# A change to a kernel

A Trainium2 kernel in Tile for eight cores. Each change is traced through the code before it is run; then its result is given, and at the end why.

## The inputs

From the reference program:

~~~python
kernel_name = 'mk_sandwich_d1_jaxref_r8_95e8ee'
~~~

The reference program's inputs, by name, type and shape, before any split over the cores:

~~~text
L0_attn_hidden_size: bfloat16 [4, 512, 512]
L0_attn_Wq_c: bfloat16 [192, 512]
L0_attn_bq_c: bfloat16 [192]
L0_attn_Wq_up: bfloat16 [6144, 192]
L0_attn_bq_up: bfloat16 [6144]
L0_attn_Wkv_c: bfloat16 [128, 512]
L0_attn_bkv_c: bfloat16 [128]
L0_attn_Wkv_up: bfloat16 [8192, 64]
L0_attn_bkv_up: bfloat16 [8192]
L0_attn_Wo: bfloat16 [512, 128]
L0_attn_bo: bfloat16 [512]
L0_ffn_w1: bfloat16 [1376, 512]
L0_ffn_w2: bfloat16 [1376, 512]
L0_ffn_w3: bfloat16 [512, 1376]
~~~

## The kernel

This version passes the check below.

~~~python
import contextlib
import numpy as np
import concourse.bass as bass
import concourse.tile as tile
from concourse import mybir
from concourse.masks import make_identity
F32 = mybir.dt.float32
BF16 = mybir.dt.bfloat16
I16 = mybir.dt.int16
I32 = mybir.dt.int32
ALU = mybir.AluOpType
ACT = mybir.ActivationFunctionType
AX = mybir.AxisListType
NF4 = np.array([-1.0, -0.6961928009986877, -0.5250730514526367, -0.39491748809814453, -0.28444138169288635,
                -0.18477343022823334, -0.09105003625154495, 0.0, 0.07958029955625534, 0.16093020141124725,
                0.24611230194568634, 0.33791524171829224, 0.44070982933044434, 0.5626170039176941,
                0.7229568362236023, 1.0], dtype=np.float32)
XS, CS = 32000.0, 16384.0
BOUNDS = ((NF4[:-1] + NF4[1:]) * np.float32(0.5)).astype(np.float32)
STEPS = np.diff(np.rint(NF4.astype(np.float64) * CS))
EPS = 1e-5
SCALE = float(1.0 / np.sqrt(192.0))
ALL8 = ("core_a", "core_b", "hbm")
GROUP = [list(range(8))]
def input_shard_spec():
    return {
        "L0_attn_hidden_size": (("core_a", "core_b"), None, None),
        "L0_attn_Wq_up": (ALL8, None),
        "L0_attn_bq_up": (ALL8,),
        "L0_attn_Wkv_up": (ALL8, None),
        "L0_ffn_w1": (ALL8, None),
        "L0_ffn_w2": (ALL8, None),
        "L0_ffn_w3": (ALL8, None),
    }
def kernel(tc, ins, outs):
    nc = tc.nc
    x_in = ins["L0_attn_hidden_size"]
    wqc, bqc = ins["L0_attn_Wq_c"], ins["L0_attn_bq_c"]
    wqu, bqu = ins["L0_attn_Wq_up"], ins["L0_attn_bq_up"]
    wkc, bkc = ins["L0_attn_Wkv_c"], ins["L0_attn_bkv_c"]
    wku, bku = ins["L0_attn_Wkv_up"], ins["L0_attn_bkv_up"]
    wo, bo = ins["L0_attn_Wo"], ins["L0_attn_bo"]
    w1, w2, w3 = ins["L0_ffn_w1"], ins["L0_ffn_w2"], ins["L0_ffn_w3"]
    out = outs[0]
    with contextlib.ExitStack() as es:
        cst = es.enter_context(tc.sbuf_pool(name="cst", bufs=1))
        wk = es.enter_context(tc.sbuf_pool(name="wk", bufs=2))
        ps_s = es.enter_context(tc.psum_pool(name="ps_s", bufs=2))
        ps_q = es.enter_context(tc.psum_pool(name="ps_q", bufs=1))
        ps_v = es.enter_context(tc.psum_pool(name="ps_v", bufs=1))
        ps_m = es.enter_context(tc.psum_pool(name="ps_m", bufs=1))
        ps_o = es.enter_context(tc.psum_pool(name="ps_o", bufs=1))
        dr = es.enter_context(tc.tile_pool(name="dr", bufs=1, space=bass.MemoryType.DRAM))
        x_sb = cst.tile([128, 4, 512], BF16, name="x_sb")
        xv = x_in[0].rearrange("(t p) d -> p t d", p=128)
        nc.sync.dma_start(out=x_sb[:, 0:2, :], in_=xv[:, 0:2, :])
        wkk = cst.tile([128, 4, 64], BF16, name="wkk")
        wku_h = wku[:, :].rearrange("(h kv r) c -> kv r h c", h=4, kv=2)
        nc.scalar.dma_start(out=wkk[:], in_=wku_h[0])
        wqn = cst.tile([128, 4, 256], BF16, name="wqn")
        wqr = cst.tile([64, 4, 256], BF16, name="wqr")
        nc.vector.memset(wqn[:, :, 192:256], 0.0)
        nc.vector.memset(wqr[:, :, 192:256], 0.0)
        wqu_h = wqu[:, :].rearrange("(h r) c -> r h c", h=4)
        bqu_h = bqu[:].rearrange("(h r o) -> r h o", h=4, o=1)
        nc.sync.dma_start(out=x_sb[:, 2:4, :], in_=xv[:, 2:4, :])
        nc.scalar.dma_start(out=wqn[:, :, 0:192], in_=wqu_h[0:128])
        nc.scalar.dma_start(out=wqr[:, :, 0:192], in_=wqu_h[128:192])
        with nc.allow_non_contiguous_dma(reason="small bias columns"):
            nc.sync.dma_start(out=wqn[:, :, 192:193], in_=bqu_h[0:128])
            nc.sync.dma_start(out=wqr[:, :, 192:193], in_=bqu_h[128:192])
        wkc_sb = cst.tile([128, 512], BF16, name="wkc_sb")
        nc.sync.dma_start(out=wkc_sb[:], in_=wkc[:, :])
        wqc_sb = cst.tile([96, 2, 512], BF16, name="wqc_sb")
        nc.sync.dma_start(out=wqc_sb[:], in_=wqc[:, :].rearrange("(t p) d -> p t d", p=96))
        wa = cst.tile([128, 3, 512], BF16, name="wa")
        nc.vector.memset(wa[:, 2, :], 0.0)
        nc.sync.dma_start(out=wa[:, 0, :], in_=w1[0:128, :])
        nc.sync.dma_start(out=wa[:, 1, :], in_=w2[0:128, :])
        nc.sync.dma_start(out=wa[0:44, 2, :], in_=w1[128:172, :])
        nc.sync.dma_start(out=wa[44:88, 2, :], in_=w2[128:172, :])
        wvv = cst.tile([128, 4, 64], BF16, name="wvv")
        nc.sync.dma_start(out=wvv[:], in_=wku_h[1])
        wb = cst.tile([128, 704], BF16, name="wb")
        nc.vector.memset(wb[:, 640:704], 0.0)
        w3f = w3[:, :].flatten()
        nc.sync.dma_start(out=wb[:, 0:640], in_=w3f[0:81920].rearrange("(p f) -> p f", p=128))
        nc.sync.dma_start(out=wb[0:96, 640:704], in_=w3f[81920:88064].rearrange("(p f) -> p f", p=96))
        bv_sb = cst.tile([32, 128], BF16, name="bv_sb")
        nc.sync.dma_start(out=bv_sb[:], in_=bku[:].rearrange("(h r) -> h r", h=32)[:, 128:256])
        bo_sb = cst.tile([1, 512], BF16, name="bo_sb")
        nc.sync.dma_start(out=bo_sb[:], in_=bo[:].rearrange("(o r) -> o r", o=1))
        wo_sb = cst.tile([128, 4, 128], BF16, name="wo_sb")
        nc.sync.dma_start(out=wo_sb[:], in_=wo[:, :].rearrange("(t p) v -> p t v", p=128))
        ident = cst.tile([128, 128], BF16, name="ident")
        make_identity(nc, ident[:])
        bcol = cst.tile([128, 3], BF16, name="bcol")
        with nc.allow_non_contiguous_dma(reason="small bias columns"):
            nc.gpsimd.dma_start(out=bcol[:, 0:1], in_=bkc[:].rearrange("(p o) -> p o", o=1))
            nc.gpsimd.dma_start(out=bcol[:, 1:2], in_=bqc[0:128].rearrange("(p o) -> p o", o=1))
            nc.gpsimd.dma_start(out=bcol[0:64, 2:3], in_=bqc[128:192].rearrange("(p o) -> p o", o=1))
        own_pe = (nc.tensor.partition_id() % 2) * 256
        own_dve = (nc.vector.partition_id() % 2) * 2
        warm = cst.tile([128, 512], BF16, name="warm")
        nc.vector.memset(warm[:], 0.0)
        eps_t = cst.tile([128, 1], F32, name="eps_t")
        nc.vector.memset(eps_t[:], EPS)
        ones = cst.tile([32, 128], BF16, name="ones")
        nc.vector.memset(ones[:], 1.0)
        kva = cst.tile([128, 4, 65], BF16, name="kva")
        nc.vector.memset(kva[:, :, 64:65], 1.0)
        qc = cst.tile([128, 2, 256], BF16, name="qc")
        nc.vector.memset(qc[64:128, 1, :], 0.0)
        nc.vector.memset(qc[64:65, 1, :], 1.0)
        xT = cst.tile([128, 4, 4, 128], BF16, name="xT")
        mm = cst.tile([128, 2, 512], BF16, name="mm")
        em = [cst.tile([128, 8, 512], BF16, name=f"em{i}") for i in range(2)]
        mv_ = cst.tile([128, 256], BF16, name="mv_")
        ev = cst.tile([128, 8, 256], BF16, name="ev")
        wkT = cst.tile([128, 4, 128], BF16, name="wkT")
        wqT = cst.tile([128, 4, 192], BF16, name="wqT")
        bcolf = cst.tile([128, 3], F32, name="bcolf")
        kvT = cst.tile([128, 512], BF16, name="kvT")
        scr = cst.tile([128, 1], F32, name="scr")
        def warm_up(n):
            pw = ps_o.tile([128, 512], F32, name="pw", tag="o")
            for i in range(n):
                nc.tensor.matmul(out=pw[:], lhsT=warm[:, 0:128], rhs=warm[:], start=(i == 0), stop=(i == n - 1))
        def transposes(srcs, pool=ps_m, tag="m"):
            pt = pool.tile([128, 1024], BF16, name="pt", tag=tag)
            off = 0
            for s in srcs:
                k, m = s.shape
                nc.tensor.transpose(pt[0:m, off:off + k], s, ident[0:k, 0:k])
                off += k
            return pt
        def means(srcs):
            n = len(srcs)
            mv = wk.tile([128, n, 2], F32, name="mv", tag=f"mv{n}")
            for i, src in enumerate(srcs):
                st = wk.tile([128, 6], F32, name="st", tag=f"st{i}")
                nc.vector.bn_stats(out=st[:], in_=src)
                nc.vector.bn_aggr(out=mv[:, i, :], in_=st[:])
            return mv
        def stats(src):
            mv = means([src])
            v = wk.tile([128, 1], F32, name="v")
            nc.vector.tensor_scalar(out=v[:], in0=mv[:, :, 1], scalar1=EPS, scalar2=None, op0=ALU.add)
            hv = wk.tile([128, 1], F32, name="hv")
            yi = wk.tile([128, 1], I32, name="yi")
            nc.vector.tensor_scalar(out=yi[:], in0=v[:].bitcast(I32), scalar1=-0.5, scalar2=float(0x5F3759DF), op0=ALU.mult, op1=ALU.add)
            nc.vector.tensor_scalar(out=hv[:], in0=v[:], scalar1=-0.5, scalar2=None, op0=ALU.mult)
            y = yi[:].bitcast(F32)
            rs = wk.tile([128, 1], F32, name="rs")
            sq = wk.tile([128, 1], F32, name="sq")
            for it in range(2):
                nc.vector.scalar_tensor_tensor(out=sq[:], in0=y, scalar=y, in1=hv[:], op0=ALU.mult, op1=ALU.mult)
                nc.vector.scalar_tensor_tensor(out=rs[:], in0=sq[:], scalar=1.5, in1=y, op0=ALU.add, op1=ALU.mult)
                y = rs[:]
            return mv, rs
        def stats_sqrt(srcs):
            n = len(srcs)
            mv = means(srcs)
            sd = wk.tile([128, n], F32, name="sd", tag=f"sd{n}")
            nc.scalar.activation(out=sd[:], in_=mv[:, :, 1], func=ACT.Sqrt, bias=eps_t[:])
            rs = wk.tile([128, n], F32, name="rs", tag=f"rs{n}s")
            nc.vector.reciprocal(out=rs[:], in_=sd[:])
            return mv, rs
        def normalize(dst, src, mv, rs, i):
            nc.vector.tensor_scalar(out=dst, in0=src, scalar1=mv[:, i, 0:1], scalar2=rs[:, i:i + 1],
                                    op0=ALU.subtract, op1=ALU.mult)
        END = 1e9
        m12 = cst.tile([128, 8, 172], BF16, name="m12")
        m3 = cst.tile([128, 704], BF16, name="m3")
        e12 = cst.tile([128, 8, 8, 172], BF16, name="e12")
        e3 = cst.tile([128, 8, 704], BF16, name="e3")
        am, xx = {}, {}
        wsrc = [wa[:].rearrange("p a (b k) -> p (a b) k", k=64), wb[:].rearrange("p (b k) -> p b k", k=64)]
        def nf4_scale(i):
            src = wsrc[i]
            nb = src.shape[1]
            am[i] = cst.tile([128, nb], F32, name=f"am{i}")
            for b0 in range(0, nb, 8):
                b1 = min(nb, b0 + 8)
                nc.vector.tensor_reduce(out=am[i][:, b0:b1], in_=src[:, b0:b1], axis=AX.X, op=ALU.max, apply_absolute_value=True)
            rc = cst.tile([128, nb], F32, name=f"rc{i}")
            nc.vector.tensor_scalar(out=rc[:], in0=am[i][:], scalar1=1.2e-38, scalar2=None, op0=ALU.max)
            nc.vector.reciprocal(out=rc[:], in_=rc[:])
            nc.vector.tensor_scalar(out=am[i][:], in0=am[i][:], scalar1=1.0 / CS, scalar2=None, op0=ALU.mult)
            xx[i] = cst.tile([128, nb, 64], F32, name=f"xx{i}")
            nc.gpsimd.tensor_tensor(out=xx[i][:], in0=src, in1=rc[:].unsqueeze(2).to_broadcast([128, nb, 64]), op=ALU.mult)
        def nf4(i, pool_levels, finish):
            nb = wsrc[i].shape[1]
            n = nb * 64
            xi = cst.tile([128, n], I16, name=f"xi{i}")
            nc.vector.tensor_scalar(out=xi[:], in0=xx[i][:].rearrange("p b k -> p (b k)"), scalar1=XS, scalar2=None, op0=ALU.mult)
            yield 60 + n // 2
            acs, late = {}, None
            for k in sorted(range(15), key=lambda k: k not in pool_levels[:2]):
                w = "p" if k in pool_levels else "d"
                first = w not in acs
                if first:
                    acs[w] = z = cst.tile([128, n], I16, name=f"ac{i}{w}")
                else:
                    z = wk.tile([128, n], I16, name="zz", tag=f"zz{i}{w}")
                up = k >= 7
                nc.vector.tensor_scalar(out=z[:], in0=xi[:], scalar1=float(BOUNDS[k]) * XS, scalar2=float(STEPS[k]) * (1 if up else -1),
                                        op0=ALU.is_gt if up else ALU.is_le, op1=ALU.mult)
                yield 70 + n // 4
                if late is not None:
                    nc.vector.tensor_tensor(out=acs["d"][:], in0=acs["d"][:], in1=late[:], op=ALU.add)
                    late = None
                    yield 70 + n // 2
                if not first:
                    if w == "p":
                        nc.gpsimd.tensor_tensor(out=acs[w][:], in0=acs[w][:], in1=z[:], op=ALU.add)
                    else:
                        late = z
            if late is not None:
                nc.vector.tensor_tensor(out=acs["d"][:], in0=acs["d"][:], in1=late[:], op=ALU.add)
                yield 70 + n // 2
            nc.vector.tensor_tensor(out=acs["d"][:], in0=acs["d"][:], in1=acs["p"][:], op=ALU.add)
            yield 70 + n // 2
            d = cst.tile([128, nb, 64], BF16, name=f"dq{i}")
            nc.vector.tensor_tensor(out=d[:], in0=acs["d"][:].rearrange("p (b k) -> p b k", k=64),
                                    in1=am[i][:].unsqueeze(2).to_broadcast([128, nb, 64]), op=ALU.mult)
            yield END
            yield from finish(d)
        PEE, ACTE, DVEE = mybir.EngineType.PE, mybir.EngineType.Activation, mybir.EngineType.DVE
        with tc.manual_schedule(engines={PEE, ACTE, DVEE}):
            warm_up(10)
            mv, rs = stats_sqrt([x_sb[:, t, :] for t in range(4)])
            for p in range(2):
                pm = (ps_v if p == 0 else ps_q).tile([128, 2, 2, 128], F32, name="pm", tag="v" if p == 0 else "q")
                for k in range(2):
                    for i in range(2):
                        nc.tensor.matmul(out=pm[:, k, i, 0:64], lhsT=wqn[:, 2 * p + i, 128 * k:128 * k + 128], rhs=wkk[:, 2 * p + i, :], start=True, stop=True)
                for k in range(2):
                    for i in range(2):
                        nc.tensor.matmul(out=pm[:, k, i, 64:128], lhsT=wqr[:, 2 * p + i, 128 * k:128 * k + 128], rhs=ident[0:64, 0:64], start=True, stop=True)
                nc.scalar.copy(out=mm[:, p, :], in_=pm[:].rearrange("p k i c -> p (k i c)"))
            ptk = transposes([wkc_sb[:, 128 * c:128 * c + 128] for c in range(4)])
            nc.scalar.copy(out=wkT[:].rearrange("p c k -> p (c k)"), in_=ptk[:, 0:512])
            xns = []
            for t in range(4):
                xn = wk.tile([128, 512], BF16, name="xn")
                normalize(xn[:], x_sb[:, t, :], mv, rs, t)
                pt = transposes([xn[:, 128 * c:128 * c + 128] for c in range(4)], ps_s, "s")
                src = pt[:, 0:512].rearrange("p (c k) -> p c k", c=4)
                if t == 0:
                    ptq = transposes([wqc_sb[:, u, 128 * c:128 * c + 128] for c in range(4) for u in range(2)])
                if t == 2:
                    nc.vector.tensor_copy(out=wqT[:].rearrange("p c k -> p (c k)"), in_=ptq[:, 0:768])
                nc.scalar.copy(out=xT[:, :, t, :], in_=src)
            nc.vector.tensor_copy(out=bcolf[:, 0:2], in_=bcol[:, 0:2])
            nc.vector.tensor_copy(out=bcolf[0:64, 2:3], in_=bcol[0:64, 2:3])
            nc.scalar.activation(out=scr[:], in_=eps_t[:], func=ACT.Exp)
            ptv = transposes([wvv[:, 2 * i:2 * i + 2, :].rearrange("p a k -> p (a k)") for i in range(2)])
            nc.vector.tensor_copy(out=mv_[:], in_=ptv[:, 0:256])
            pk = ps_v.tile([128, 512], F32, name="pk", tag="v")
            for t in range(3):
                for c in range(4):
                    nc.tensor.matmul(out=pk[:, 128 * t:128 * t + 128], lhsT=wkT[:, c, :], rhs=xT[:, c, t, :], start=(c == 0), stop=(c == 3))
            pq = ps_q.tile([128, 2, 256], F32, name="pq", tag="q")
            for m in range(2):
                n = 128 - 64 * m
                for c in range(4):
                    nc.tensor.matmul(out=pq[0:n, m, :], lhsT=wqT[:, c, 128 * m:128 * m + n],
                                     rhs=xT[:, c].rearrange("p t k -> p (t k)")[:, bass.ds(own_pe, 256)], start=(c == 0), stop=(c == 3))
                nc.vector.tensor_scalar(out=qc[0:n, m, :], in0=pq[0:n, m, :], scalar1=bcolf[0:n, 1 + m:2 + m], scalar2=None, op0=ALU.add)
            for c in range(4):
                nc.tensor.matmul(out=pk[:, 384:512], lhsT=wkT[:, c, :], rhs=xT[:, c, 3, :], start=(c == 0), stop=(c == 3))
            nf4_scale(0)
            nc.scalar.activation(out=kvT[:], in_=pk[:], func=ACT.Identity, bias=bcolf[:, 0:1])
        with tc.collective(replica_groups=GROUP, shared_outs=[em[0][:], ev[:], em[1][:]], sems=3) as cc:
            s0, s1, s2 = cc.sems
            waits = []
            for dst, src, sem in ((em[0], mm[:, 0, :], s0), (em[1], mm[:, 1, :], s1), (ev, mv_[:], s2)):
                waits.append((sem, cc.remote_dma_broadcast_einops(dst[:], src, remote_sem=sem, repeat="R p f -> S p R f"), dst))
            for sem, inc, dst in waits:
                cc.wait_inc(sem, inc, acquire=[dst[:]])
        def finish_w3(d):
            w3d = dr.tile([88064], BF16, name="w3d")
            db = d[:].rearrange("p b k -> p (b k)")
            nc.sync.dma_start(out=w3d[0:81920].rearrange("(p f) -> p f", p=128), in_=db[:, 0:640])
            nc.sync.dma_start(out=w3d[81920:88064].rearrange("(p f) -> p f", p=96), in_=db[0:96, 640:704])
            w3n = cst.tile([64, 1376], BF16, name="w3n")
            nc.sync.dma_start(out=w3n[:], in_=w3d[:].rearrange("(p f) -> p f", p=64))
            yield END
            yield END
            v3 = m3[:].rearrange("p (t d) -> p t d", t=11)
            nc.vector.memset(v3[:, 10, :], 0.0)
            pt = transposes([w3n[:, 128 * t:128 * t + 128] for t in range(10)])
            nc.vector.tensor_copy(out=m3[:, 0:640], in_=pt[:, 0:640])
            pt = transposes([w3n[:, 1280:1376]])
            nc.vector.tensor_copy(out=v3[0:96, 10, :], in_=pt[0:96, 0:64])
            yield END
        def finish_w12(d):
            da = d[:].rearrange("p (a b) k -> p a (b k)", a=3)
            v12 = m12[:].rearrange("p (w c) j -> p w c j", w=2)
            for w in range(2):
                pt = transposes([da[:, w, 128 * c:128 * c + 128] for c in range(4)])
                nc.vector.tensor_copy(out=v12[:, w, :, 0:128], in_=pt[:, 0:512].rearrange("p (c j) -> p c j", c=4))
                yield END
            pt = transposes([da[0:88, 2, 128 * c:128 * c + 128] for c in range(4)])
            nc.vector.tensor_copy(out=v12[:, :, :, 128:172].rearrange("p w c j -> p c w j"),
                                  in_=pt[:, 0:352].rearrange("p (c w j) -> p c w j", c=4, w=2))
            yield END
        def nf4_all():
            yield from nf4(0, (0, 2, 4, 6, 8, 10, 12), finish_w12)
            with tc.collective(replica_groups=GROUP, shared_outs=[e12[:]], sems=1) as cc:
                (r12,) = cc.sems
                i12 = cc.remote_dma_broadcast_einops(e12[:], m12[:], remote_sem=r12, repeat="R p g j -> S p g R j")
                cc.wait_inc(r12, i12, acquire=[e12[:]])
            yield from nf4(1, (0, 2, 4, 6, 8, 10, 12), finish_w3)
            with tc.collective(replica_groups=GROUP, shared_outs=[e3[:]], sems=1) as cc:
                (r3,) = cc.sems
                i3 = cc.remote_dma_broadcast_einops(e3[:], m3[:], remote_sem=r3, repeat="R p f -> S p R f")
                cc.wait_inc(r3, i3, acquire=[e3[:]])
        rl = cst.tile([128, 16, 4], F32, name="rl")
        poT = {}
        q, pTs, x, ct = {}, {}, {}, {}
        def att_q(it):
            a, j = divmod(it, 8)
            p, c = divmod(j, 4)
            pq = ps_q.tile([128, 4, 128], F32, name="pqh", tag="q")
            for i in range(4):
                for k in range(2):
                    w = em[p][:, 2 * c + i // 2, 256 * k + 128 * (i % 2):256 * k + 128 * (i % 2) + 128]
                    nc.tensor.matmul(out=pq[:, i, :], lhsT=w, rhs=qc[:, k, 128 * a:128 * a + 128], start=(k == 0), stop=(k == 1))
            q[it] = wk.tile([128, 512], BF16, name="qT")
            nc.scalar.copy(out=q[it][:], in_=pq[:].rearrange("p a k -> p (a k)"))
        def att_s(it, k2):
            if k2 == 0:
                pTs[it] = wk.tile([128, 4, 512], BF16, name="pT")
            s = ps_s.tile([128, 2, 512], F32, name="s", tag="s")
            for k in range(2):
                c = 2 * k2 + k
                nc.tensor.matmul(out=s[:, k, :], lhsT=kvT[:, 128 * c:128 * c + 128], rhs=q[it][:], start=True, stop=True)
            nc.scalar.activation(out=pTs[it][:, 2 * k2:2 * k2 + 2, :], in_=s[:], func=ACT.Exp, scale=SCALE)
        def att_v(it):
            pv = ps_v.tile([128, 4, 65], F32, name="pv", tag="v")
            for i in range(4):
                for c in range(4):
                    nc.tensor.matmul(out=pv[:, i, :], lhsT=pTs[it][:, c, 128 * i:128 * i + 128], rhs=kva[:, c, :],
                                     start=(c == 0), stop=(c == 3))
            nc.vector.reciprocal(out=rl[:, it, :], in_=pv[:, :, 64])
            x[it] = wk.tile([128, 4, 64], BF16, name="cx")
            nc.vector.tensor_tensor(out=x[it][:], in0=pv[:, :, 0:64], in1=rl[:, it, :].unsqueeze(2).to_broadcast([128, 4, 64]), op=ALU.mult)
        def att_t(it):
            pt = transposes([x[it][:, 2 * i:2 * i + 2, :].rearrange("p a k -> p (a k)") for i in range(2)])
            ct[it] = wk.tile([128, 2, 128], BF16, name="ct")
            nc.vector.tensor_copy(out=ct[it][:].rearrange("p a k -> p (a k)"), in_=pt[:, 0:256])
        def att_c(it):
            a, j = divmod(it, 8)
            p, c = divmod(j, 4)
            if j == 0:
                poT[a] = ps_o.tile([128, 128], F32, name="po", tag="o")
            for i in range(2):
                w = ev[:, 2 * c + i, 128 * p:128 * p + 128]
                nc.tensor.matmul(out=poT[a][:], lhsT=w, rhs=ct[it][:, i, :], start=(j == 0 and i == 0), stop=(j == 7 and i == 1))
        x1 = cst.tile([128, 2, 512], F32, name="x1")
        x2T = cst.tile([128, 2, 4, 128], BF16, name="x2T")
        woT = cst.tile([128, 512], BF16, name="woT")
        bvs = cst.tile([128, 1], F32, name="bvs")
        def small_weights():
            pt = transposes([wo_sb[:, t, :] for t in range(4)])
            nc.vector.tensor_copy(out=woT[:], in_=pt[:, 0:512])
            pb = ps_m.tile([128, 512], F32, name="pb", tag="m")
            nc.tensor.matmul(out=pb[:, 0:1], lhsT=bv_sb[:], rhs=ones[0:32, 0:1], start=True, stop=True)
            nc.vector.tensor_copy(out=bvs[:], in_=pb[:, 0:1])
        def att_out(a):
            oT = wk.tile([128, 128], BF16, name="oT")
            nc.vector.tensor_scalar(out=oT[:], in0=poT[a][:], scalar1=bvs[:], scalar2=None, op0=ALU.add)
            yield END
            pa = ps_m.tile([128, 512], F32, name="pa", tag="m")
            nc.tensor.matmul(out=pa[:], lhsT=oT[:], rhs=woT[:], start=True, stop=False)
            nc.tensor.matmul(out=pa[:], lhsT=ones[0:1, :], rhs=bo_sb[:], start=False, stop=True)
            pas = wk.tile([128, 512], F32, name="pas")
            nc.scalar.copy(out=pas[:], in_=pa[:])
            yield END
            mv, rs = stats(pas[:])
            z = wk.tile([128, 512], F32, name="z")
            nc.vector.scalar_tensor_tensor(out=z[:], in0=pas[:], scalar=rs[:], in1=x_sb[:, bass.ds(own_dve + a, 1), :].rearrange("p o d -> p (o d)"),
                                           op0=ALU.mult, op1=ALU.add)
            c1 = wk.tile([128, 1], F32, name="c1")
            nc.vector.tensor_tensor(out=c1[:], in0=mv[:, 0, 0:1], in1=rs[:], op=ALU.mult)
            yield END
            mv, rs = stats(z[:])
            xn = wk.tile([128, 512], BF16, name="xn")
            normalize(xn[:], z[:], mv, rs, 0)
            nc.gpsimd.tensor_scalar(out=x1[:, a, :], in0=z[:], scalar1=c1[:], scalar2=None, op0=ALU.subtract)
            yield END
            pt = transposes([xn[:, 128 * c:128 * c + 128] for c in range(4)])
            nc.scalar.copy(out=x2T[:, a].rearrange("p c k -> p (c k)"), in_=pt[:, 0:512])
            yield END
        v12 = e12[:].rearrange("p (w c) r j -> p w c (r j)", w=2)
        v3 = e3[:].rearrange("p r (t d) -> p r t d", t=11)
        def gate_up(a):
            hT[a] = cst.tile([128, 11, 128], BF16, name=f"hT{a}")
            for t2 in range(6):
                nt = 2 if t2 < 5 else 1
                rows = 128 if t2 < 5 else 96
                pg = ps_s.tile([128, 2, 2, 128], F32, name="pg", tag="s")
                for i in range(nt):
                    t = 2 * t2 + i
                    for u in range(2):
                        for c in range(4):
                            nc.tensor.matmul(out=pg[0:rows, u, i, :], lhsT=v12[:, u, c, 128 * t:128 * t + rows], rhs=x2T[:, a, c, :],
                                             start=(c == 0), stop=(c == 3))
                sg = wk.tile([128, 2, 128], F32, name="sg")
                sl = (slice(0, rows), slice(0, nt))
                gate, up = pg[0:rows, 0, 0:nt, :], pg[0:rows, 1, 0:nt, :]
                nc.scalar.activation(out=sg[sl], in_=gate, func=ACT.Tanh, scale=0.5)
                nc.vector.scalar_tensor_tensor(out=sg[sl], in0=sg[sl], scalar=1.0, in1=gate, op0=ALU.add, op1=ALU.mult)
                nc.vector.scalar_tensor_tensor(out=hT[a][0:rows, 2 * t2:2 * t2 + nt, :], in0=sg[sl], scalar=0.5, in1=up, op0=ALU.mult, op1=ALU.mult)
                yield
        def down(a):
            pd = ps_v.tile([128, 512], F32, name="pd", tag="v")
            for k in range(11):
                rows = 128 if k < 10 else 96
                nc.tensor.matmul(out=pd[:], lhsT=hT[a][0:rows, k, :], rhs=v3[0:rows, :, k, :], start=(k == 0), stop=(k == 10))
            return pd
        outv = out[:, :, :].rearrange("b s d -> (b s) d").rearrange("(r t p) d -> t p r d", r=8, t=2)
        def send(a, pd):
            mv, rs = stats_sqrt([pd[:]])
            y = wk.tile([128, 512], F32, name="y")
            res = [cst.tile([128, 8, 256], BF16, name=f"res{a}{i}") for i in range(2)]
            for i in range(2):
                cs = slice(256 * i, 256 * i + 256)
                normalize(y[:, cs], pd[:, cs], mv, rs, 0)
                nc.vector.tensor_tensor(out=fin[a][i][:], in0=y[:, cs], in1=x1[:, a, cs], op=ALU.add)
            with tc.collective(replica_groups=GROUP, shared_outs=[r[:] for r in res], sems=2) as cc:
                inc = [cc.remote_dma_broadcast_einops(res[i][:], fin[a][i][:], remote_sem=cc.sems[i], repeat="R p f -> S p R f") for i in range(2)]
                for i in range(2):
                    cc.wait_inc(cc.sems[i], inc[i], acquire=[res[i][:]])
            for i in range(2):
                (nc.sync if i == 0 else nc.scalar).dma_start(out=outv[a, :, :, 256 * i:256 * i + 256], in_=res[i][:])
        hT = {}
        fin = [[cst.tile([128, 256], BF16, name=f"fin{a}{i}") for i in range(2)] for a in range(2)]
        work = nf4_all()
        queue = []
        def advance(budget):
            if queue:
                if next(queue[0], None) is None:
                    queue.pop(0)
                budget -= 700
            while budget > 0:
                t = next(work, None)
                if t is None:
                    break
                budget -= t
        with tc.manual_schedule(engines={PEE, ACTE, DVEE}):
            att_q(0)
            att_s(0, 0)
            pt = ps_m.tile([128, 1024], BF16, name="pt", tag="m")
            for c in range(4):
                nc.tensor.transpose(pt[:, 64 * c:64 * c + 64], kvT[0:64, 128 * c:128 * c + 128], ident[0:64, 0:64])
            nc.vector.tensor_copy(out=kva[:, :, 0:64], in_=pt[:, 0:256].rearrange("p (c k) -> p c k", c=4))
            att_q(1)
            att_s(0, 1)
            nf4_scale(1)
            advance(3000)
            for it in range(17):
                if it < 15:
                    att_s(it + 1, 0)
                if it < 14:
                    att_q(it + 2)
                if it > 0:
                    att_t(it - 1)
                if it < 16:
                    att_v(it)
                if it < 15:
                    att_s(it + 1, 1)
                if it > 0:
                    att_c(it - 1)
                if it == 2:
                    small_weights()
                if it == 8:
                    queue.append(att_out(0))
                advance(1250 if it < 15 else 0)
        with tc.manual_schedule(engines={PEE}):
            ao, g0, g1 = att_out(1), gate_up(0), gate_up(1)
            next(ao)
            next(ao)
            for i in range(6):
                next(g0)
                if i == 1:
                    next(ao)
                if i == 3:
                    next(ao)
            next(ao)
            for _ in g0:
                pass
            for _ in g1:
                pass
            nc.scalar.activation(out=scr[:], in_=hT[1][:, 9, 0:1], func=ACT.Sqrt, scale=0.0, bias=eps_t[:])
            advance(1e12)
            pd0 = down(0)
            send(0, pd0)
            pd1 = down(1)
            send(1, pd1)
~~~

## The check

Each version is built for the chip and then run in the instruction-level simulator with its race detector on. The run must end, and the outputs must be finite and agree with the reference within bounds. A version can fail by a data race, a semaphore race, a deadlock, NaN or inf, wrong values, a read of memory that it has not written, or a refusal by the build. The simulator fills memory that was never written with NaN and refuses most reads of bytes that still belong to an earlier tile. Tile gives a tile its slot at its first write; tiles of one tag take their slots in the order in which the code first writes them, while other ready work may be reordered; a deadlock over slots is found when the kernel is built.

## Change 1, to the kernel above

~~~diff
--- before.py
+++ after.py
@@ -92,6 +92,9 @@
         nc.sync.dma_start(out=bo_sb[:], in_=bo[:].rearrange("(o r) -> o r", o=1))
         wo_sb = cst.tile([128, 4, 128], BF16, name="wo_sb")
         nc.sync.dma_start(out=wo_sb[:], in_=wo[:, :].rearrange("(t p) v -> p t v", p=128))
+        own = (nc.sync.partition_id() % 2) * 256
+        xo = cst.tile([128, 2, 512], BF16, name="xo")
+        nc.sync.dma_start(out=xo[:], in_=x_in[0, bass.ds(own, 256), :].rearrange("(t p) d -> p t d", p=128))
         ident = cst.tile([128, 128], BF16, name="ident")
         make_identity(nc, ident[:])
         bcol = cst.tile([128, 3], BF16, name="bcol")
@@ -100,7 +103,6 @@
             nc.gpsimd.dma_start(out=bcol[:, 1:2], in_=bqc[0:128].rearrange("(p o) -> p o", o=1))
             nc.gpsimd.dma_start(out=bcol[0:64, 2:3], in_=bqc[128:192].rearrange("(p o) -> p o", o=1))
         own_pe = (nc.tensor.partition_id() % 2) * 256
-        own_dve = (nc.vector.partition_id() % 2) * 2
         warm = cst.tile([128, 512], BF16, name="warm")
         nc.vector.memset(warm[:], 0.0)
         eps_t = cst.tile([128, 1], F32, name="eps_t")
@@ -174,27 +176,30 @@
         m3 = cst.tile([128, 704], BF16, name="m3")
         e12 = cst.tile([128, 8, 8, 172], BF16, name="e12")
         e3 = cst.tile([128, 8, 704], BF16, name="e3")
-        am, xx = {}, {}
+        am, rc, xi = {}, {}, {}
         wsrc = [wa[:].rearrange("p a (b k) -> p (a b) k", k=64), wb[:].rearrange("p (b k) -> p b k", k=64)]
         def nf4_scale(i):
             src = wsrc[i]
             nb = src.shape[1]
+            parts = [(b0, min(nb, b0 + 8)) for b0 in range(0, nb, 8)]
             am[i] = cst.tile([128, nb], F32, name=f"am{i}")
-            for b0 in range(0, nb, 8):
-                b1 = min(nb, b0 + 8)
+            rc[i] = cst.tile([128, nb], F32, name=f"rc{i}")
+            xi[i] = cst.tile([128, nb, 64], I16, name=f"xi{i}")
+            for b0, b1 in parts:
                 nc.vector.tensor_reduce(out=am[i][:, b0:b1], in_=src[:, b0:b1], axis=AX.X, op=ALU.max, apply_absolute_value=True)
-            rc = cst.tile([128, nb], F32, name=f"rc{i}")
-            nc.vector.tensor_scalar(out=rc[:], in0=am[i][:], scalar1=1.2e-38, scalar2=None, op0=ALU.max)
-            nc.vector.reciprocal(out=rc[:], in_=rc[:])
+                yield
+            nc.vector.tensor_scalar(out=rc[i][:], in0=am[i][:], scalar1=4e-34, scalar2=1.0 / XS, op0=ALU.max, op1=ALU.mult)
+            nc.vector.reciprocal(out=rc[i][:], in_=rc[i][:])
             nc.vector.tensor_scalar(out=am[i][:], in0=am[i][:], scalar1=1.0 / CS, scalar2=None, op0=ALU.mult)
-            xx[i] = cst.tile([128, nb, 64], F32, name=f"xx{i}")
-            nc.gpsimd.tensor_tensor(out=xx[i][:], in0=src, in1=rc[:].unsqueeze(2).to_broadcast([128, nb, 64]), op=ALU.mult)
+            yield
+            for b0, b1 in parts:
+                nc.vector.tensor_tensor(out=xi[i][:, b0:b1], in0=src[:, b0:b1],
+                                        in1=rc[i][:, b0:b1].unsqueeze(2).to_broadcast([128, b1 - b0, 64]), op=ALU.mult)
+                yield
         def nf4(i, pool_levels, finish):
             nb = wsrc[i].shape[1]
             n = nb * 64
-            xi = cst.tile([128, n], I16, name=f"xi{i}")
-            nc.vector.tensor_scalar(out=xi[:], in0=xx[i][:].rearrange("p b k -> p (b k)"), scalar1=XS, scalar2=None, op0=ALU.mult)
-            yield 60 + n // 2
+            xf = xi[i][:].rearrange("p b k -> p (b k)")
             acs, late = {}, None
             for k in sorted(range(15), key=lambda k: k not in pool_levels[:2]):
                 w = "p" if k in pool_levels else "d"
@@ -204,7 +209,7 @@
                 else:
                     z = wk.tile([128, n], I16, name="zz", tag=f"zz{i}{w}")
                 up = k >= 7
-                nc.vector.tensor_scalar(out=z[:], in0=xi[:], scalar1=float(BOUNDS[k]) * XS, scalar2=float(STEPS[k]) * (1 if up else -1),
+                nc.vector.tensor_scalar(out=z[:], in0=xf, scalar1=float(BOUNDS[k]) * XS, scalar2=float(STEPS[k]) * (1 if up else -1),
                                         op0=ALU.is_gt if up else ALU.is_le, op1=ALU.mult)
                 yield 70 + n // 4
                 if late is not None:
@@ -222,10 +227,9 @@
             nc.vector.tensor_tensor(out=acs["d"][:], in0=acs["d"][:], in1=acs["p"][:], op=ALU.add)
             yield 70 + n // 2
             d = cst.tile([128, nb, 64], BF16, name=f"dq{i}")
-            nc.vector.tensor_tensor(out=d[:], in0=acs["d"][:].rearrange("p (b k) -> p b k", k=64),
-                                    in1=am[i][:].unsqueeze(2).to_broadcast([128, nb, 64]), op=ALU.mult)
-            yield END
-            yield from finish(d)
+            yield from finish(d, lambda b0, b1: nc.vector.tensor_tensor(
+                out=d[:, b0:b1], in0=acs["d"][:].rearrange("p (b k) -> p b k", k=64)[:, b0:b1],
+                in1=am[i][:, b0:b1].unsqueeze(2).to_broadcast([128, b1 - b0, 64]), op=ALU.mult))
         PEE, ACTE, DVEE = mybir.EngineType.PE, mybir.EngineType.Activation, mybir.EngineType.DVE
         with tc.manual_schedule(engines={PEE, ACTE, DVEE}):
             warm_up(10)
@@ -241,26 +245,24 @@
                 nc.scalar.copy(out=mm[:, p, :], in_=pm[:].rearrange("p k i c -> p (k i c)"))
             ptk = transposes([wkc_sb[:, 128 * c:128 * c + 128] for c in range(4)])
             nc.scalar.copy(out=wkT[:].rearrange("p c k -> p (c k)"), in_=ptk[:, 0:512])
+            scale0 = nf4_scale(0)
             xns = []
             for t in range(4):
-                xn = wk.tile([128, 512], BF16, name="xn")
+                xn = cst.tile([128, 512], BF16, name=f"xn{t}")
                 normalize(xn[:], x_sb[:, t, :], mv, rs, t)
-                pt = transposes([xn[:, 128 * c:128 * c + 128] for c in range(4)], ps_s, "s")
+                xns.append(xn)
+            for t in range(4):
+                pool, tag = ((ps_s, "s"), (ps_s, "s"), (ps_v, "v"), (ps_q, "q"))[t]
+                pt = transposes([xns[t][:, 128 * c:128 * c + 128] for c in range(4)], pool, tag)
                 src = pt[:, 0:512].rearrange("p (c k) -> p c k", c=4)
-                if t == 0:
+                (nc.vector.tensor_copy if t == 3 else nc.scalar.copy)(out=xT[:, :, t, :], in_=src)
+                if t == 1:
                     ptq = transposes([wqc_sb[:, u, 128 * c:128 * c + 128] for c in range(4) for u in range(2)])
-                if t == 2:
                     nc.vector.tensor_copy(out=wqT[:].rearrange("p c k -> p (c k)"), in_=ptq[:, 0:768])
-                nc.scalar.copy(out=xT[:, :, t, :], in_=src)
+            nc.scalar.activation(out=scr[:], in_=eps_t[:], func=ACT.Exp)
             nc.vector.tensor_copy(out=bcolf[:, 0:2], in_=bcol[:, 0:2])
             nc.vector.tensor_copy(out=bcolf[0:64, 2:3], in_=bcol[0:64, 2:3])
-            nc.scalar.activation(out=scr[:], in_=eps_t[:], func=ACT.Exp)
-            ptv = transposes([wvv[:, 2 * i:2 * i + 2, :].rearrange("p a k -> p (a k)") for i in range(2)])
-            nc.vector.tensor_copy(out=mv_[:], in_=ptv[:, 0:256])
-            pk = ps_v.tile([128, 512], F32, name="pk", tag="v")
-            for t in range(3):
-                for c in range(4):
-                    nc.tensor.matmul(out=pk[:, 128 * t:128 * t + 128], lhsT=wkT[:, c, :], rhs=xT[:, c, t, :], start=(c == 0), stop=(c == 3))
+            next(scale0)
             pq = ps_q.tile([128, 2, 256], F32, name="pq", tag="q")
             for m in range(2):
                 n = 128 - 64 * m
@@ -268,10 +270,14 @@
                     nc.tensor.matmul(out=pq[0:n, m, :], lhsT=wqT[:, c, 128 * m:128 * m + n],
                                      rhs=xT[:, c].rearrange("p t k -> p (t k)")[:, bass.ds(own_pe, 256)], start=(c == 0), stop=(c == 3))
                 nc.vector.tensor_scalar(out=qc[0:n, m, :], in0=pq[0:n, m, :], scalar1=bcolf[0:n, 1 + m:2 + m], scalar2=None, op0=ALU.add)
+            pk = ps_v.tile([128, 512], F32, name="pk", tag="v")
             for c in range(4):
-                nc.tensor.matmul(out=pk[:, 384:512], lhsT=wkT[:, c, :], rhs=xT[:, c, 3, :], start=(c == 0), stop=(c == 3))
-            nf4_scale(0)
+                nc.tensor.matmul(out=pk[:], lhsT=wkT[:, c, :], rhs=xT[:, c].rearrange("p t k -> p (t k)"), start=(c == 0), stop=(c == 3))
             nc.scalar.activation(out=kvT[:], in_=pk[:], func=ACT.Identity, bias=bcolf[:, 0:1])
+            ptv = transposes([wvv[:, 2 * i:2 * i + 2, :].rearrange("p a k -> p (a k)") for i in range(2)])
+            nc.vector.tensor_copy(out=mv_[:], in_=ptv[:, 0:256])
+            for _ in scale0:
+                pass
         with tc.collective(replica_groups=GROUP, shared_outs=[em[0][:], ev[:], em[1][:]], sems=3) as cc:
             s0, s1, s2 = cc.sems
             waits = []
@@ -279,7 +285,8 @@
                 waits.append((sem, cc.remote_dma_broadcast_einops(dst[:], src, remote_sem=sem, repeat="R p f -> S p R f"), dst))
             for sem, inc, dst in waits:
                 cc.wait_inc(sem, inc, acquire=[dst[:]])
-        def finish_w3(d):
+        def finish_w3(d, scale):
+            scale(0, 11)
             w3d = dr.tile([88064], BF16, name="w3d")
             db = d[:].rearrange("p b k -> p (b k)")
             nc.sync.dma_start(out=w3d[0:81920].rearrange("(p f) -> p f", p=128), in_=db[:, 0:640])
@@ -288,35 +295,36 @@
             nc.sync.dma_start(out=w3n[:], in_=w3d[:].rearrange("(p f) -> p f", p=64))
             yield END
             yield END
+            yield END
             v3 = m3[:].rearrange("p (t d) -> p t d", t=11)
             nc.vector.memset(v3[:, 10, :], 0.0)
             pt = transposes([w3n[:, 128 * t:128 * t + 128] for t in range(10)])
             nc.vector.tensor_copy(out=m3[:, 0:640], in_=pt[:, 0:640])
             pt = transposes([w3n[:, 1280:1376]])
             nc.vector.tensor_copy(out=v3[0:96, 10, :], in_=pt[0:96, 0:64])
-            yield END
-        def finish_w12(d):
+            with tc.collective(replica_groups=GROUP, shared_outs=[e3[:]], sems=1) as cc:
+                (r3,) = cc.sems
+                i3 = cc.remote_dma_broadcast_einops(e3[:], m3[:], remote_sem=r3, repeat="R p f -> S p R f")
+                cc.wait_inc(r3, i3, acquire=[e3[:]])
+            yield END
+        def finish_w12(d, scale):
             da = d[:].rearrange("p (a b) k -> p a (b k)", a=3)
             v12 = m12[:].rearrange("p (w c) j -> p w c j", w=2)
-            for w in range(2):
-                pt = transposes([da[:, w, 128 * c:128 * c + 128] for c in range(4)])
-                nc.vector.tensor_copy(out=v12[:, w, :, 0:128], in_=pt[:, 0:512].rearrange("p (c j) -> p c j", c=4))
+            for w in range(3):
+                scale(8 * w, 8 * w + 8)
                 yield END
-            pt = transposes([da[0:88, 2, 128 * c:128 * c + 128] for c in range(4)])
-            nc.vector.tensor_copy(out=v12[:, :, :, 128:172].rearrange("p w c j -> p c w j"),
-                                  in_=pt[:, 0:352].rearrange("p (c w j) -> p c w j", c=4, w=2))
-            yield END
-        def nf4_all():
-            yield from nf4(0, (0, 2, 4, 6, 8, 10, 12), finish_w12)
+                if w < 2:
+                    pt = transposes([da[:, w, 128 * c:128 * c + 128] for c in range(4)])
+                    nc.vector.tensor_copy(out=v12[:, w, :, 0:128], in_=pt[:, 0:512].rearrange("p (c j) -> p c j", c=4))
+                else:
+                    pt = transposes([da[0:88, 2, 128 * c:128 * c + 128] for c in range(4)])
+                    nc.vector.tensor_copy(out=v12[:, :, :, 128:172].rearrange("p w c j -> p c w j"),
+                                          in_=pt[:, 0:352].rearrange("p (c w j) -> p c w j", c=4, w=2))
             with tc.collective(replica_groups=GROUP, shared_outs=[e12[:]], sems=1) as cc:
                 (r12,) = cc.sems
                 i12 = cc.remote_dma_broadcast_einops(e12[:], m12[:], remote_sem=r12, repeat="R p g j -> S p g R j")
                 cc.wait_inc(r12, i12, acquire=[e12[:]])
-            yield from nf4(1, (0, 2, 4, 6, 8, 10, 12), finish_w3)
-            with tc.collective(replica_groups=GROUP, shared_outs=[e3[:]], sems=1) as cc:
-                (r3,) = cc.sems
-                i3 = cc.remote_dma_broadcast_einops(e3[:], m3[:], remote_sem=r3, repeat="R p f -> S p R f")
-                cc.wait_inc(r3, i3, acquire=[e3[:]])
+            yield END
         rl = cst.tile([128, 16, 4], F32, name="rl")
         poT = {}
         q, pTs, x, ct = {}, {}, {}, {}
@@ -381,7 +389,7 @@
             yield END
             mv, rs = stats(pas[:])
             z = wk.tile([128, 512], F32, name="z")
-            nc.vector.scalar_tensor_tensor(out=z[:], in0=pas[:], scalar=rs[:], in1=x_sb[:, bass.ds(own_dve + a, 1), :].rearrange("p o d -> p (o d)"),
+            nc.vector.scalar_tensor_tensor(out=z[:], in0=pas[:], scalar=rs[:], in1=xo[:, a, :],
                                            op0=ALU.mult, op1=ALU.add)
             c1 = wk.tile([128, 1], F32, name="c1")
             nc.vector.tensor_tensor(out=c1[:], in0=mv[:, 0, 0:1], in1=rs[:], op=ALU.mult)
@@ -438,18 +446,26 @@
                 (nc.sync if i == 0 else nc.scalar).dma_start(out=outv[a, :, :, 256 * i:256 * i + 256], in_=res[i][:])
         hT = {}
         fin = [[cst.tile([128, 256], BF16, name=f"fin{a}{i}") for i in range(2)] for a in range(2)]
-        work = nf4_all()
+        lanes = [[nf4(0, (0, 2, 4, 6, 8, 10, 12), finish_w12)], [nf4(1, (0, 2, 4, 6, 8, 10, 12), finish_w3)]]
         queue = []
+        carry = [0.0]
         def advance(budget):
+            budget += carry[0]
             if queue:
                 if next(queue[0], None) is None:
                     queue.pop(0)
-                budget -= 700
-            while budget > 0:
-                t = next(work, None)
-                if t is None:
-                    break
-                budget -= t
+                budget -= 900
+            for lane in lanes:
+                while budget > 0 and lane:
+                    t = next(lane[0], None)
+                    if t is None:
+                        lane.pop()
+                    elif t == END:
+                        budget -= 500
+                        break
+                    else:
+                        budget -= t
+            carry[0] = min(0.0, budget)
         with tc.manual_schedule(engines={PEE, ACTE, DVEE}):
             att_q(0)
             att_s(0, 0)
@@ -459,7 +475,6 @@
             nc.vector.tensor_copy(out=kva[:, :, 0:64], in_=pt[:, 0:256].rearrange("p (c k) -> p c k", c=4))
             att_q(1)
             att_s(0, 1)
-            nf4_scale(1)
             advance(3000)
             for it in range(17):
                 if it < 15:
@@ -474,11 +489,15 @@
                     att_s(it + 1, 1)
                 if it > 0:
                     att_c(it - 1)
+                if it == 1:
+                    for _ in nf4_scale(1):
+                        pass
                 if it == 2:
                     small_weights()
-                if it == 8:
+                if it == 10:
                     queue.append(att_out(0))
-                advance(1250 if it < 15 else 0)
+                if it < 15 and it != 1:
+                    advance(1450)
         with tc.manual_schedule(engines={PEE}):
             ao, g0, g1 = att_out(1), gate_up(0), gate_up(1)
             next(ao)
@@ -495,7 +514,10 @@
             for _ in g1:
                 pass
             nc.scalar.activation(out=scr[:], in_=hT[1][:, 9, 0:1], func=ACT.Sqrt, scale=0.0, bias=eps_t[:])
-            advance(1e12)
+            for lane in lanes:
+                for g in lane:
+                    for _ in g:
+                        pass
             pd0 = down(0)
             send(0, pd0)
             pd1 = down(1)
~~~

### Trace

1. The hunks in order.
 - Loads: `xo` (128×2×512 BF16, 2 KiB per partition) by `nc.sync` at a register offset `own`; `own_dve` goes.
 - `nf4_scale` becomes a generator writing `xi[i]` (I16) on DVE; `xx` and the Pool multiply go; the 1/XS factor moves into `rc`.
 - `nf4` reads `xf`; the dequantising multiply becomes a lambda handed to `finish`.
 - First manual block: `xn0..3` in `cst`, transposes spread over tags s, s, v, q; `pk` comes after `pq`; `ptv` moves later; `scale0` is interleaved.
 - `finish_w3` and `finish_w12` take `scale` and hold their own collectives.
 - `att_out` reads `xo[:, a, :]`.
 - `advance` gets two lanes and a carry; `nf4_scale(1)` moves to `it == 1`; `queue.append(att_out(0))` moves from `it == 8` to `it == 10`; advance is skipped at `it` 1, 15 and 16.
 - The tail drains the lanes.

2. `xo`. Does it hold the rows that `x_sb[:, own_dve + a]` held? `own` is 0 or 256 and the view `(t p) d -> p t d` gives rows own + 128t + p. The old index was (0 or 2) + a over 128-row blocks. These are the same rows, and a DMA write precedes the DVE read by a Tile dependency.

3. The quantiser. `rc = 1/(max(am, 4e-34)/32000)`. The smallest denominator is 1.25e-38, still normal, with reciprocal 8e37, finite. A zero block gives 0·8e37 = 0. The largest |x|·rc is about 32000, below 32767, so I16 holds it. DVE reads BF16 and F32 from SBUF and writes I16 to SBUF, an ordinary `tensor_tensor`. The parts 0–8, 8–16, 16–24 (and 0–8, 8–11) cover every column.

4. First block, PSUM tags. `pt` of [128,1024] BF16 is 2 KiB, one bank. Tag v is first written by `pm` (p=0), then `pt` t=2, then `pk`; tag q by `pm` (p=1), `pt` t=3, `pq`. Each earlier tile is copied out (`mm` or `xT`) in code before the next is first written. Tag m runs `ptk`, `ptq`, `ptv`, with `wkT` and `wqT` copied between. `pk` now has one accumulation over 512 columns, one bank, with start at c=0. `for _ in scale0` exhausts the generator, so `xi[0]` is complete. No cycle here.

5. Lanes: can `nf4(1)` start before `xi[1]` exists? Lane 0 has n = 1536: 15 compares at 454 = 6810, seven late adds at 838 = 5866, one merge of 838; total 13514. `advance(3000)` and the call at `it == 0` supply 4450, so no END is reached and `budget` is spent before lane 1 is tried. `nf4_scale(1)` then runs at `it == 1`. The name exists in time.

6. Does lane 0 finish before `gate_up` reads `e12`? The supply passes 13514 near `it == 8`; three transposed parts and the collective follow over the next calls. About six calls remain up to `it == 14`, some cut by 900, so the collective falls inside the loop, though the margin narrows in the last calls. `nf4_all` order is otherwise preserved, since each lane runs its own generator.

7. `att_out(0)` moved by two trips. Which tile does it read, and what happens to that slot meanwhile? Its first piece is `nc.vector.tensor_scalar(out=oT[:], in0=poT[a][:], ...)` with a = 0. `poT[a]` comes from `ps_o`, opened with `bufs=1`, tag "o". `att_c(it)` writes `if j == 0: poT[a] = ps_o.tile(...)`.
 - it = 1: `att_c(0)`, a=0, j=0: first write of poT[0], taking the single slot after `pw`.
 - it = 8: `att_c(7)`, j=7, closes the accumulation with stop.
 - it = 9: `att_c(8)`, divmod(8, 8) = (1, 0): a new tile poT[1] and its first matmul.
 - it = 10: `queue.append(att_out(0))`, then `advance(1450)` runs its first `next`, reading poT[0].
 Before the change the append at `it == 8` preceded `advance` in that trip, so the read stood before `att_c(8)`. Now it stands after it.

8. Could a second slot exist for poT[1]? PSUM banks: ps_s has two tiles of 4 KiB, 4 banks; q, v, m, o one each: 8 of 8. Tag "o" has one slot. poT[1]'s first write therefore needs poT[0] released, and a release depends on all accessors, the `oT` read of trip 10 included.

9. Could that DVE read be brought forward? The loop is inside `tc.manual_schedule(engines={PEE, ACTE, DVEE})`, which by its name and use fixes PE, ACT and DVE to code order. PE stops at the first matmul of `att_c(8)`. Behind it on PE stand, in trip 10, `att_s(11, 0)`, `att_q(12)`, `att_t(9)`, `att_v(10)`. On DVE, ahead of the `oT` read, stand the copy of `att_t(9)` into `ct[9]`, which needs PE's transposes of trip 10, and `reciprocal` on `pv` of `att_v(10)`, which needs PE's matmuls of trip 10. So PE waits for DVE's `oT`, and DVE waits for PE work queued behind the waiting matmul. PE is held to code order, so later matmuls cannot slip past. The cycle is closed.

10. Remaining places. `att_out(0)` has five yields and gets five `next` calls at `it` 10 to 14, the fifth after `x2T[:, 0]` is written, so dropping the call at 15 loses nothing. `att_out(1)` reads poT[1], with no later "o" tile. `finish_w12` writes all three parts of `m12` before its collective. SBUF: `xx` frees about 8.75 KiB, while `xo` and four `xn` add 6 KiB; space shrinks.

11. Weighing. The values, shapes and lanes hold up. The moved append puts the only evacuation of poT[0] after the first write of its successor in a one-slot tag, with a dependence back from DVE to PE under fixed order. That holds on every schedule and needs no timing, so a slot deadlock found during the build is to be expected, before any value is computed.

Verdict before the run: it deadlocks (chance of passing: 3 in 100).

### Result

The version deadlocked.

~~~text
concourse.bass_interp.DeadlockException: Deadlock detected!
Tile po_919 (needed by I-920, InstMatmult from kernel.py::369) is waiting for a slot of tag 'o' of pool 'ps_o' (bufs=1); all of that tag's slots are held by po_488.
If the tiles on a line above must be live at the same time, raise bufs= for their tag or give some of them another tag.
Core 0, ins I-921, InstMatmult from kernel.py::369 deadlocked waiting for instruction I-920, InstMatmult from kernel.py::369 to start in instruction I-921
Core 0, ins I-923, InstMatmult from kernel.py::136 deadlocked waiting for instruction I-921, InstMatmult from kernel.py::369 to start in instruction I-923
Core 0, ins I-924, InstMatmult from kernel.py::136 deadlocked waiting for instruction I-923, InstMatmult from kernel.py::136 to start in instruction I-924
Core 0, ins I-925, InstMatmult from kernel.py::136 deadlocked waiting for instruction I-924, InstMatmult from kernel.py::136 to start in instruction I-925
Core 0, ins I-927, InstTensorCopy from kernel.py::318 deadlocked waiting for instruction I-923, InstMatmult from kernel.py::136 to complete in instruction I-927
Core 0, ins I-927, InstTensorCopy from kernel.py::318 deadlocked waiting for instruction I-925, InstMatmult from kernels/t
~~~

## Trying a fix

Steps 7 to 9 found it: po_919 is poT[1], first written by att_c(8); po_488 is poT[0], holding tag 'o' until the oT read that `if it == 10:` queues. The repair can put that read after att_c(7) and before att_c(8): only trip 8's advance fits there.

~~~diff
--- before.py
+++ after.py
@@ -495,5 +495,5 @@
                 if it == 2:
                     small_weights()
-                if it == 10:
+                if it == 8:
                     queue.append(att_out(0))
                 if it < 15 and it != 1:
~~~

The read of poT[0] again precedes the first write of poT[1]. The 900 charges now fall in trips 8 to 13. Lane 0 has spent 13514 after trip 7 (carry -364); its END pieces run in trips 8 to 11 with budgets 186, 236, 286 and 336, so e12 is sent in trip 11, before gate_up. Lane 1 starts in trip 12 and is drained before down. A fault hidden in the reordered first block or the xo load remains the main risk. Chance of passing: 89 in 100.

The patched version was refused by the build.

~~~text
(TensorTensor: I-389)Source Kernel "test_kernel:timed_kernel"File "kernel.py",line 221 [ERROR] [NCC_EBIR039] Integer operation add with dtype int16 not supported on Pool engine - This operation/dtype combination is not supported on Pool engine. Bitwise ops (and, or, xor, not) are only supported on DVE for 32-bit integers. abs_value_int is a unary op and not valid for TensorTensor.
~~~

### A second try, on top of the first

The slot message of the first try is gone and the build now refuses an instruction that it hid. Line 221, counted from the change's hunk headers, is the `nc.gpsimd.tensor_tensor` in nf4 that adds `z` to `acs[w]`, both I16. The order puts k = 0 first, which fills `acs["p"]`, then k = 2, whose z takes the first such Pool add, likely I-389. No line of the change touches this add; the printed starting kernel has it too, and the message does not explain why that version was accepted. The repair has to supply an engine or dtype that is allowed. DVE already adds I16 tiles for `late` and for the merge. A 32-bit dtype on Pool would roughly double the p tiles, about 13 KiB more per partition in a nearly full SBUF. No other printed Pool compute line takes I16 operands.

~~~diff
--- before.py
+++ after.py
@@ -219,5 +219,5 @@
                 if not first:
                     if w == "p":
-                        nc.gpsimd.tensor_tensor(out=acs[w][:], in0=acs[w][:], in1=z[:], op=ALU.add)
+                        nc.vector.tensor_tensor(out=acs[w][:], in0=acs[w][:], in1=z[:], op=ALU.add)
                     else:
                         late = z
~~~

The six Pool adds per nf4 generator go to DVE, with the same operands and integer sums below 32768, as the `late` adds use. Each follows the compare that makes its z, so manual order adds no cycle, and no yield or budget moves, so e12 is still sent in trip 11. SBUF is unchanged. The risk is that the build next refuses something else that the first refused instruction hid, the I16 adds on DVE included. Chance of passing: 82 in 100.

The patched version passed the check.

The run confirms both edits together. The queue edit cures the slot cycle and takes back part of the change, the later start of `att_out(0)`. The DVE edit removes the refused Pool add by moving it to DVE; 32-bit integer accumulators on Pool are another possible repair, with more SBUF. Why the starting kernel passed with the same add stays unexplained. The patched version was not run on a chip.

## Why change 1 failed

A slot must be released before its successor's first write. With one slot and each engine held to code order, the last read of poT[0] must not wait, through the work ahead of it on DVE, for PE work queued behind the first matmul of `att_c(8)`. In change 1 it does. This comes from the code and the message. In the passing kernel, `queue.append(att_out(0))` at `it == 8` preceded the same trip's `advance`, so the read stood before `att_c(8)`.

The second rule is the build's, as its message for this TensorTensor puts it: an int16 add is not supported on Pool. Nothing printed shows what protected that line in the starting kernel.

On a chip. The build stops while the instructions are being ordered, so no program exists and nothing reaches a chip.

The trace in hindsight. Steps 7 to 9 decided it.

Step 6 is false in "`nf4_all` order is otherwise preserved". `nf4_all` is removed. In the failing version supply reaches 14600 at trip 8 against 13514, leaving 1086, and the first END costs 500. The remaining 586 starts `nf4(1)` before the `e12` collective, which falls in trip 11. In the patched version the 900 charge in trip 8 prevents that, and `nf4(1)` starts in trip 12.

Step 9 lists only trip 10 work behind the stalled matmul. The nearer link is trip 9's `finish_w12` transposes and their copy, which the message shows.

The result settles the slot doubt. The value checks in steps 2 and 3 were not reached in the failing version; the patched version ran with both parts in place and its outputs agreed with the reference. No step weighed the I16 adds on Pool, which the change leaves alone and the build refused once the slot fault was gone.

To carry over. When a change moves the piece that evacuates an accumulator to a later trip of an order-fixed loop, find the first write that needs the slot again: with `bufs=1`, that of the next tile of the tag. The build deadlocks when the last read stands behind work on its own engine that waits for work queued behind that write. Placing the last read before that write in code order avoids this cycle.
